# A change to a kernel

A Trainium2 kernel in Tile. Each change is traced through the code before it is run; then its result is given, and at the end why.

## The inputs

From the reference program:

~~~python
kernel_name = 'mk_gnn_preln_d1_gnn_r8_57709c'
_drawn_inputs = setup_inputs
def setup_inputs(seed: int=0):
    np.random.seed(seed)
    _w = jnp.asarray
    def _rec_inputs():
        import jax
        import jax.numpy as jnp
        _gk = jax.random.key(seed)
        x = -0.0003713 + 1 * jax.random.normal(jax.random.fold_in(_gk, 1), (12500, 128), jnp.float32)
        src = jax.random.randint(jax.random.fold_in(_gk, 2), (200000,), 0, 12500, jnp.int32)
        dst = jax.random.randint(jax.random.fold_in(_gk, 3), (200000,), 0, 12500, jnp.int32)
        _o = jnp.argsort(dst, stable=True)
        src = src[_o]
        dst = dst[_o]
        return (x, src, dst)
    x, src, dst = _rec_inputs()
    def _L0_gnn_setup():
        import jax, jax.numpy as jnp
        import numpy as np
        N, E, D, H = (12500, 75000, 128, 512)
        key = jax.random.key(seed)
        ks = jax.random.split(key, 9)
        s = 0.05
        return {'z': jax.random.normal(ks[0], (N, D), dtype=jnp.float32), 'edge_index': jax.random.randint(ks[1], (2, E), 0, N, dtype=jnp.int64), 'Wg': jax.random.normal(ks[2], (D, D), dtype=jnp.float32) * s, 'Ws': jax.random.normal(ks[3], (D, D), dtype=jnp.float32) * s, 'bg': jnp.zeros((D,), dtype=jnp.float32), 'W1': jax.random.normal(ks[4], (D, H), dtype=jnp.float32) * s, 'b1': jnp.zeros((H,), dtype=jnp.float32), 'W2': jax.random.normal(ks[5], (H, H), dtype=jnp.float32) * s, 'b2': jnp.zeros((H,), dtype=jnp.float32), 'W3': jax.random.normal(ks[6], (H, D), dtype=jnp.float32) * s, 'b3': jnp.zeros((D,), dtype=jnp.float32)}
    _L0_gnn_all = _L0_gnn_setup()
    _L0_gnn_in = {k: v for k, v in _L0_gnn_all.items() if k in ('Wg', 'Ws', 'bg', 'W1', 'b1', 'W2', 'b2', 'W3', 'b3')}
    del _L0_gnn_all
    return {'x': x, 'src': src, 'dst': dst, 'L0_gnn_Wg': _L0_gnn_in['Wg'], 'L0_gnn_Ws': _L0_gnn_in['Ws'], 'L0_gnn_bg': _L0_gnn_in['bg'], 'L0_gnn_W1': _L0_gnn_in['W1'], 'L0_gnn_b1': _L0_gnn_in['b1'], 'L0_gnn_W2': _L0_gnn_in['W2'], 'L0_gnn_b2': _L0_gnn_in['b2'], 'L0_gnn_W3': _L0_gnn_in['W3'], 'L0_gnn_b3': _L0_gnn_in['b3']}
def setup_inputs(seed=0):
    import zlib
    import numpy as np
    out = dict(_drawn_inputs(seed))
    spreads = {'L0_gnn_bg': (0.0, 0.1),
     'L0_gnn_b1': (0.0, 0.1),
     'L0_gnn_b2': (0.0, 0.1),
     'L0_gnn_b3': (0.0, 0.1)}
    factors = {}
    for name, (base, spread) in spreads.items():
        noise = np.random.default_rng([zlib.crc32(name.encode()), seed]).standard_normal(out[name].shape)
        drawn = base * np.exp(spread * noise) if base else spread * noise
        out[name] = jnp.asarray(drawn.astype(out[name].dtype))
    for name, factor in factors.items():
        out[name] = (out[name] * factor).astype(out[name].dtype)
    return out
~~~

## The kernel

This version passes the check below. Parts that the changes do not touch are left out, as marked.

~~~python
from contextlib import ExitStack
import concourse.bass as bass
import concourse.tile as tile
from concourse import mybir
from concourse._compat import with_exitstack
F32 = mybir.dt.float32
BF16 = mybir.dt.bfloat16
I32 = mybir.dt.int32
U8 = mybir.dt.uint8
AF = mybir.ActivationFunctionType
ALU = mybir.AluOpType
AX = mybir.AxisListType
PSUM = bass.MemoryType.PSUM
P = 128
EPS = 1e-5
CPR = 16
BLK = 512
PIECE = 11
GRP = 8
NRAW = 10
RAW0 = 256
STEP = 112
AHEAD = 21
LATE = 28
LEAD = 16
QUICK = 1312
SPREAD = 8
EVERY = 8
AT = 3
LANES = "AV-A-SV-AV-A-SVA-"
FROM, UNTIL = 104, 1540
SBUFS = 4
MARGIN = 18
TOGETHER = 4
LOADS = 32
TAB_AT = 19360
WINDOWS = ((0, 144), (1496, 88), (1536, 56), (1552, 40))
W_RAW = 160
W_MAX = max(W_RAW, *(w for _, w in WINDOWS))
TILE_EVERY = 14
PAST = 255
MAY_BE_OFF = 240
SEEN = 656
TOLD = 14
EARLY = 3
NCOPY = 4
GPIECE = 16
GAHEAD = 3
def windowed(ctx, tc, x, src, dst, Wg, Ws, bg, W1, b1, W2, b2, W3, b3, out, flag):
    nc = tc.nc
    N, D = x.shape
    (E,) = src.shape
    H = W1.shape[1]
    HM = H // P
    NT = -(-N // P)
    NP = NT * P
    ROW = CPR * P
    NROW = -(-E // ROW)
    FULL = E // ROW
    REST = E - FULL * ROW
    NCH = -(-E // P)
    LAST = E - (NCH - 1) * P
    NCOL = NROW * CPR
# ... lines 64 to 66 left out
    assert all(c % GRP == 0 for c, _ in WINDOWS) and RAW1 <= WINDOWS[1][0]
    def raw(c):
        return RAW0 <= c < RAW1 and (c - RAW0) % STEP < GRP
    def first(w, span=per):
        return (span - w) // 2
    def window(c):
        if raw(c):
            return per * (c - c % GRP) + first(W_RAW, per * GRP), W_RAW
        w = [w for c0, w in WINDOWS if c0 <= c][-1]
        return per * c + first(w), w
    each = E // N
    spans = [(first(W_RAW, per * GRP) - per * GRP, W_RAW + per * GRP), *((first(w) - per, w + per) for _, w in WINDOWS)]
    off = max(max(-f, f + w) for f, w in spans)
    ahead_of = P + MAY_BE_OFF
    past_end = P * (each + 1) + SEEN
    pad_dst = 2 * N // (PAST + 1) * (PAST + 1) + PAST
    assert each * N == E and pad_dst >= 2 * N - PAST and 0 < NT * P - N < P
    under, over = off + -(-ahead_of // each), off + -(-(SEEN - MAY_BE_OFF) // each)
    assert off + max(under, over) <= PAST
    assert all(under <= n <= N - over or n % (PAST + 1) != PAST for n in range(N))
    lanes = ([], [], [])
    for i, c in enumerate(c for c in range(AT, NCH, EVERY) if FROM <= c < UNTIL and not raw(c)):
        kind = LANES[i % len(LANES)]
        if kind != "-":
            lanes["SAV".index(kind)].append(c)
    apart = sum(lanes, [])
    blocks, n = [], 0
    for w in [BLK] * (N // BLK - 1) + [BLK // 2] + [P] * 2 + [P - 16]:
        blocks.append((n, w))
        n += w
    blocks.append((n, N - n))
    assert 0 < N - n <= P
    dram = ctx.enter_context(tc.tile_pool(name="dram", bufs=1, space=bass.MemoryType.DRAM))
    const = ctx.enter_context(tc.tile_pool(name="const", bufs=1))
    raws = ctx.enter_context(tc.tile_pool(name="raws", bufs=1))
    rows_in = ctx.enter_context(tc.tile_pool(name="rows_in", bufs=AHEAD))
    rows_one = ctx.enter_context(tc.tile_pool(name="rows_one", bufs=SBUFS))
    ps_c = ctx.enter_context(tc.tile_pool(name="ps_c", bufs=1, space=PSUM))
    ps_a = ctx.enter_context(tc.tile_pool(name="ps_a", bufs=2, space=PSUM))
    ps_m = ctx.enter_context(tc.tile_pool(name="ps_m", bufs=3, space=PSUM))
    ps_b = ctx.enter_context(tc.tile_pool(name="ps_b", bufs=1, space=PSUM))
    ps_t = ctx.enter_context(tc.tile_pool(name="ps_t", bufs=1, space=PSUM))
    rsrc = const.tile([P, NRAW, GRP], I32, name="rsrc")
    rdst = const.tile([P, NRAW, GRP], I32, name="rdst")
    for t, a in ((rsrc, src), (rdst, dst)):
        a = a[RAW0 * P : RAW1 * P].rearrange("(u e) -> u e", u=NRAW)[:, : GRP * P]
        for u0, u1 in ((0, 1), (1, NRAW)):
            nc.sync.dma_start(t[:, u0:u1], a[u0:u1].rearrange("u (p k) -> p u k", p=P))
    jp = const.tile([P, P], I32, name="jp")
    nc.gpsimd.iota(jp, pattern=[[1, P]], base=0, channel_multiplier=-1)
    lane_i = const.tile([P, W_MAX], I32, name="lane_i")
    nc.gpsimd.iota(lane_i, pattern=[[1, W_MAX]], base=0, channel_multiplier=0)
    row_i = const.tile([P, NROW], I32, name="row_i")
    nc.gpsimd.iota(row_i, pattern=[[per * CPR, NROW]], base=0, channel_multiplier=0)
    q_i = const.tile([P, CPR], I32, name="q_i")
    nc.gpsimd.iota(q_i, pattern=[[per, CPR]], base=first(WINDOWS[0][1]), channel_multiplier=0)
    raw_rows = []
    for g in range(NRAW):
        t = raws.tile([P, GRP, D], F32, name=f"raw{g}")
        for j in range(GRP):
            nc.gpsimd.indirect_dma_start(
                out=t[:, j, :], out_offset=None, in_=x,
                in_offset=bass.IndirectOffsetOnAxis(ap=rsrc[:, g, j : j + 1], axis=0),
            )
        raw_rows.append(t)
    ident = const.tile([P, P], F32, name="ident")
    nc.vector.tensor_scalar(ident, jp, 0.0, None, op0=ALU.is_equal)
    eps = const.tile([P, 1], F32, name="eps")
    nc.vector.memset(eps, EPS)
    shared = ps_c.tile([P, BLK], F32, name="shared")
    lane, row_f = shared[:, :W_MAX], shared[:, W_MAX : W_MAX + NROW]
    stats_raw = shared[:, BLK - 2 * NRAW * GRP :].rearrange("p (s c) -> p s c", s=2)
    assert W_MAX + NROW + 2 * NRAW * GRP <= BLK
    nc.vector.tensor_copy(lane, lane_i)
    def flat(t):
        return t.rearrange("p a b -> p (a b)")
    htab = dram.tile([NP, D], F32, name="htab")
    bytes_at = dram.tile([ahead_of + NROW * ROW + past_end], U8, name="bytes_at")
    tab = const.tile([P, NP], F32, name="tab")
    scol = const.tile([P, NCOL], I32, name="scol")
    ROWB = 4 * D
    places = [const.tile([NROW, CPR // EVERY, P], I32, name=f"place{i}") for i in range(2)]
    dloc = const.tile([P, NCOL], F32, name="dloc")
    OHS = 3
    oh_bufs = [const.tile([P, GRP, WINDOWS[0][1]], F32, name=f"oh{i}") for i in range(OHS)]
    near = const.tile([P, NRAW, GRP], F32, name="near")
    degs = const.tile([P, NT], F32, name="degs")
    found = const.tile([P, NT], F32, name="found")
    firsts = const.tile([NROW, CPR], F32, name="firsts")
    begins = const.tile([1, NT], I32, name="begins")
    parity = const.tile([P, 2], F32, name="parity")
    for i in range(2):
        nc.vector.tensor_scalar(parity[:, i : i + 1], jp[:, :1], -1.0, float(i * P), op0=ALU.mult, op1=ALU.add)
    def spread(f, k):
        return f[:, :, None].to_broadcast([P, k, D])
    def centre(pool, xt, k, stats, bufs=2):
        nc.vector.tensor_reduce(stats[:, 0], xt, AX.X, ALU.add)
        nc.vector.scalar_tensor_tensor(xt, spread(stats[:, 0], k), -1.0 / D, xt, op0=ALU.mult, op1=ALU.add)
        sq = (pool.tile([P, PIECE, D], F32, name="sq") if bufs > 1 else pool.tile([P, GRP, W_RAW], F32, name="ohr", bufs=1)[:, :, :D])[:, :k]
        if bufs > 1:
            nc.scalar.activation(sq, xt, AF.Square)
        else:
            nc.vector.tensor_tensor(sq, xt, xt, op=ALU.mult)
        nc.vector.tensor_reduce(stats[:, 1], sq, AX.X, ALU.add)
    def factors(stats):
        nc.scalar.activation(stats[:, 1], stats[:, 1], AF.Sqrt, bias=eps, scale=1.0 / D)
        nc.vector.reciprocal(stats[:, 1], stats[:, 1])
    def scale(h, xt, k, stats):
        nc.vector.scalar_tensor_tensor(h, xt, 0.0, spread(stats[:, 1], k), op0=ALU.max, op1=ALU.mult)
    with tc.tile_pool(name="setup", bufs=1) as sp, tc.tile_pool(name="ln", bufs=2) as ln:
        def indices(name, a, pad, keep):
            r = sp.tile([NROW, ROW], I32, name="idx_raw")
            nc.vector.memset(r, pad)
            even = FULL // 16 * 16
            for s0, s1 in ((0, even), (even, FULL)):
                if s1 > s0:
                    nc.scalar.dma_start(r[s0:s1, :], a[s0 * ROW : s1 * ROW].rearrange("(p e) -> p e", e=ROW))
            nc.scalar.dma_start(r[FULL : FULL + 1, :REST], a[FULL * ROW : E].rearrange("(p e) -> p e", p=1))
            if name == "src":
                some = r.rearrange("r (q p) -> r q p", p=P)[:, AT::EVERY]
                for to, step, first_at in zip(places, (ROWB, 4), (0, TAB_AT)):
                    nc.vector.tensor_scalar(to, some, float(step), float(first_at), op0=ALU.mult, op1=ALU.add)
            else:
                r8 = flat(oh_bufs[0]).bitcast(U8)[:NROW, :ROW]
                nc.scalar.copy(r8, r.bitcast(U8).rearrange("r (e b) -> r e b", b=4)[:, :, 0])
                end = ahead_of + NROW * ROW
                nc.scalar.dma_start(bytes_at[ahead_of:end].rearrange("(r e) -> r e", e=ROW), r8)
                past = flat(oh_bufs[1]).bitcast(U8)[:1, : max(ahead_of, past_end)]
                nc.vector.memset(past, PAST)
                nc.scalar.dma_start(bytes_at[:ahead_of].rearrange("(o e) -> o e", o=1), past[:, :ahead_of])
                nc.scalar.dma_start(bytes_at[end:].rearrange("(o e) -> o e", o=1), past[:, :past_end])
            rf = sp.tile([NROW, ROW], F32, name="idx_f")
            nc.vector.tensor_copy(rf, r)
            if name == "dst":
                nc.vector.tensor_copy(firsts, rf.rearrange("r (q p) -> r q p", p=P)[:, :, 0])
            for q0 in range(0, CPR, 4):
                p = ps_m.tile([P, 4, P], F32, name="pm")
                for q in range(4):
                    nc.tensor.transpose(p[:, q, :NROW], rf[:, (q0 + q) * P : (q0 + q + 1) * P], ident[:NROW, :NROW])
                keep(q0, p[:, :, :NROW].rearrange("p q r -> p r q"))
        def by_row(t):
            return t.rearrange("p (r q) -> p r q", q=CPR)
        def keep_src(q0, p):
            nc.vector.tensor_copy(by_row(scol)[:, :, q0 : q0 + 4], p)
        def keep_dst(q0, p):
            nc.vector.tensor_tensor(
                by_row(dloc)[:, :, q0 : q0 + 4], p, by_row(low)[:, :, q0 : q0 + 4], op=ALU.subtract
            )
        pieces = [(0, 4), (4, PIECE - 4)] + [(t, min(PIECE, NT - t)) for t in range(PIECE, NT, PIECE)]
        for i, (t0, k) in enumerate(pieces):
            xt = ln.tile([P, PIECE, D], F32, name="xt", bufs=3)
# ... lines 218 to 226 left out
            stats = ps_a.tile([P, BLK], F32, name="agg")[:, : 2 * k].rearrange("p (s t) -> p s t", s=2)
            xt = xt[:, :k]
            centre(ln, xt, k, stats)
            factors(stats)
            h = ln.tile([P, PIECE, D], F32, name="h", bufs=2)
            scale(h[:, :k], xt, k, stats)
            nc.sync.dma_start(htab[t0 * P : (t0 + k) * P, :].rearrange("(t p) d -> p t d", p=P), h[:, :k])
        low = sp.tile([P, NCOL], F32, name="low")
        nc.vector.tensor_copy(row_f, row_i)
        nc.vector.tensor_tensor(
            by_row(low), row_f[:, :, None].to_broadcast([P, NROW, CPR]), q_i[:, None, :].to_broadcast([P, NROW, CPR]),
            op=ALU.add,
        )
# ... lines 240 to 243 left out
        steps, at = (t[:, RAW0:RAW1].rearrange("p (u k) -> p u k", k=STEP) for t in (dloc, low))
        nc.vector.tensor_copy(near, steps[:, :, :GRP])
        nc.vector.scalar_tensor_tensor(
            steps[:, :, :GRP], rdst, float(first(WINDOWS[0][1]) - first(W_RAW, per * GRP)),
            at[:, :, :1].to_broadcast([P, NRAW, GRP]), op0=ALU.add, op1=ALU.subtract,
        )
    wg = const.tile([P, D], F32, name="wg")
    nc.scalar.dma_start(wg, Wg)
    ws = const.tile([P, D], F32, name="ws")
    nc.scalar.dma_start(ws, Ws)
    w1 = const.tile([P, H], F32, name="w1")
    nc.scalar.dma_start(w1, W1)
    w2 = const.tile([P, HM, H], F32, name="w2")
    nc.scalar.dma_start(w2, W2.rearrange("(k p) f -> p k f", p=P))
    w3 = const.tile([P, HM, D], F32, name="w3")
    nc.scalar.dma_start(w3, W3.rearrange("(k p) f -> p k f", p=P))
    bgc = const.tile([P, 1], F32, name="bgc")
    nc.scalar.dma_start(bgc, bg.rearrange("(p o) -> p o", o=1))
    b1c = const.tile([P, HM], F32, name="b1c")
    b2c = const.tile([P, HM], F32, name="b2c")
# ... lines 264 to 266 left out
    b3c = const.tile([P, 1], F32, name="b3c")
    nc.scalar.dma_start(b3c, b3.rearrange("(p o) -> p o", o=1))
    hbytes = htab.rearrange("n d -> (n d)").bitcast(U8)
    tbytes = tab.bitcast(U8)
    ident_ones = const.tile([P, 1], F32, name="ident_ones")
    nc.vector.memset(ident_ones, 1.0)
    ed = ctx.enter_context(tc.tile_pool(name="ed", bufs=3))
    ml = ctx.enter_context(tc.tile_pool(name="ml", bufs=2))
    rows_t, ohs, acc = {}, {}, {}
    class pe:
        def matmul(*a, **k):
            tc.keep_in_program_order(nc.tensor.matmul(*a, **k))
        def transpose(*a, **k):
            tc.keep_in_program_order(nc.tensor.transpose(*a, **k))
    def sp_dma(*a):
        tc.keep_in_program_order(nc.sync.dma_start(*a))
    def gather(c):
        r = rows_in.tile([P, D], F32, name="rows")
        nc.gpsimd.indirect_dma_start(
            out=r, out_offset=None, in_=htab,
            in_offset=bass.IndirectOffsetOnAxis(ap=scol[:, c : c + 1], axis=0),
        )
        rows_t[c] = r
    def offsets(lane, c, p0):
        step, first_at = (4, TAB_AT) if lane else (ROWB, 0)
        r, q = divmod(c, CPR)
        kind = (mybir.EngineType.SP, mybir.EngineType.Activation, mybir.EngineType.DVE)[lane]
        loads, vs = nc.values_load_multi_w_load_instructions(
            places[min(lane, 1)][r : r + 1, q // EVERY, p0 : p0 + LOADS], engines=[kind], min_val=first_at,
            max_val=first_at + (N - 1) * step,
            skip_runtime_bounds_check_because="src holds rows of x, as the indirect DMAs take it to",
        )
        for ld in loads:
            if lane == 2 and last:
                tc.add_manual_dep(
                    ld.ins, last[0].ins.name,
                    mybir.DependencyInfo(mybir.DependencyClass.NoSync, mybir.DependencyReason.DATA), reason="issue_after",
                )
            tc.keep_in_program_order(ld)
        return enumerate(vs, p0)
    def row_loads(lane):
        for c in lanes[lane]:
            r = rows_one.tile([P, D], F32, name="srows")
            rows_t[c] = r
            rb = r.bitcast(U8)
            for p0 in range(0, P, LOADS):
                for p, v in offsets(lane, c, p0):
                    sp_dma(rb[p : p + 1, :], hbytes[bass.ds(v, ROWB)].rearrange("(o b) -> o b", o=1))
                    if (p + 1) % TOGETHER == 0:
                        yield
    columns, last = {}, []
    def column_copies(lane):
        copy = nc.scalar.copy if lane == 1 else nc.vector.tensor_copy
        for c in lanes[lane]:
            t = ed.tile([P, P], F32, name=f"cols{lane}", bufs=2)
            columns[c] = t
            tb = t.bitcast(U8)
            for p0 in range(0, P, LOADS):
                for p, v in offsets(lane, c, p0):
                    done = tc.keep_in_program_order(copy(tb[:, 4 * p : 4 * p + 4], tbytes[:, bass.ds(v - TAB_AT, 4)]))
                    if lane == 2:
                        last[:] = [done]
                    if (p + 1) % (TOGETHER if lane == 1 else LOADS) == 0:
                        yield
    def turn(c):
        pt = ps_m.tile([P, 4, P], F32, name="pm")
        pe.transpose(pt[:, 0, :], columns.pop(c), ident)
        r = ed.tile([P, D], F32, name="turned", bufs=3)
        act.copy(r, pt[:, 0, :])
        rows_t[c] = r
    class act:
        def activation(*a, **k):
            tc.keep_in_program_order(nc.scalar.activation(*a, **k))
        def copy(*a):
            tc.keep_in_program_order(nc.scalar.copy(*a))
    def raw_stats(i):
        return stats_raw[:, :, i * GRP : (i + 1) * GRP]
    def raw_scaled(i):
        h = raw_rows[i]
        scale(h, h, GRP, raw_stats(i))
        for j in range(GRP):
            rows_t[RAW0 + i * STEP + j] = h[:, j]
    nearby, newest = {}, []
    def onehot(g):
        k = min(GRP, NCH - g * GRP)
        lo, w = window(g * GRP)
        is_raw = raw(g * GRP)
        oh = ed.tile([P, GRP, W_RAW], F32, name="ohr", bufs=1) if is_raw else oh_bufs[g % OHS]
        newest[:] = [nc.vector.tensor_tensor(
            oh[:, :k, :w], lane[:, None, :w].to_broadcast([P, k, w]),
            dloc[:, g * GRP : g * GRP + k][:, :, None].to_broadcast([P, k, w]), op=ALU.is_equal,
        )]
        ohs[g] = oh
    def told_begins():
        less = flat(ed.tile([P, GRP, W_RAW], F32, name="ohr", bufs=1)).bitcast(U8)
        less = less[:NROW, : NT * CPR].rearrange("r (t q) -> r t q", q=CPR)
        nc.vector.scalar_tensor_tensor(
            less, firsts[:, None, :].to_broadcast([NROW, NT, CPR]), 1.0 / P,
            lane[:NROW, :NT, None].to_broadcast([NROW, NT, CPR]), op0=ALU.mult, op1=ALU.is_lt,
        )
        many = degs[:NROW, :]
        nc.vector.tensor_reduce(many, less, AX.X, ALU.add)
        p = flat(ps_m.tile([P, 4, P], F32, name="pm"))
        pe.matmul(p[:1, :NT], ident_ones[:NROW], many, start=True, stop=True)
        nc.vector.tensor_scalar(begins, p[:1, :NT], float(P), float(ahead_of - P - MAY_BE_OFF), op0=ALU.mult, op1=ALU.add)
    told = {}
    def seen(t):
        if t % TOLD == 0:
            u = min(t + TOLD, NT)
            loads, vs = nc.values_load_multi_w_load_instructions(
                begins[:1, t:u], engines=[mybir.EngineType.SP], min_val=0, max_val=NCH * P,
                skip_runtime_bounds_check_because="a count of chunks is at most the number of chunks",
            )
            for ld in loads:
                tc.keep_in_program_order(ld)
            told.update(enumerate(vs, t))
        w = ed.tile([P, SEEN], U8, name="nearby", bufs=4)
        at_v = bytes_at[bass.ds(told.pop(t), (P - 1) * each + SEEN)]
        sp_dma(w, bass.AP(tensor=at_v.tensor, offset=at_v.offset, ap=[[each, P], [1, SEEN]]))
        nearby[t] = w
    def tallied(t):
        w = nearby.pop(t)
        done = nc.vector.tensor_scalar(
            w, w, parity[:, t % 2 : t % 2 + 1], None, op0=ALU.is_equal, op1=ALU.add, accum_out=found[:, t : t + 1]
        )
        if newest:
            tc.add_manual_dep(
# ... lines 394 to 400 left out
    def checked():
        u = dloc[:, RAW0:RAW1].rearrange("p (u k) -> p u k", k=STEP)
        wide = WINDOWS[0][1]
# ... lines 404 to 409 left out
        ext = const.tile([P, 2, k], F32, name="ext")
# ... lines 411 to 418 left out
        worst = const.tile([P, 2], F32, name="worst")
# ... lines 420 to 422 left out
    def outside(worst):
        k = N - (NT - 1) * P
        nc.vector.tensor_reduce(worst[:, 1:], found[:, : NT - 1], AX.X, ALU.add)
        nc.vector.tensor_tensor(worst[:k, 1:], worst[:k, 1:], found[:k, NT - 1 :], op=ALU.add)
        p = flat(ps_m.tile([P, 4, P], F32, name="pm"))
        pe.matmul(p[:1, :2], ident_ones, worst, start=True, stop=True)
        missed = const.tile([1, 1], F32, name="missed")
        nc.vector.tensor_scalar(missed, p[:1, 1:2], float(E), None, op0=ALU.not_equal)
        nc.vector.tensor_tensor(flag, p[:1, :1], missed, op=ALU.max)
# ... lines 432 to 438 left out
    def count(b):
        n, m = blocks[b]
        t0, t1 = n // P, -(-(n + m) // P)
        dg = flat(ps_m.tile([P, 4, P], F32, name="pm"))
        for t in range(t0, t1):
            pe.transpose(dg[:, (t - t0) * P : (t - t0 + 1) * P], degs[:, t : t + 1].to_broadcast([P, P]), ident)
        rd = ml.tile([P, BLK], F32, name="rd", bufs=2)
        nc.vector.tensor_copy(rd[:, :m], dg[:, n - t0 * P : n - t0 * P + m])
        rds[b] = rd
    across = [[c for c in reach[b] if c in reach[b + 1]] for b in range(len(blocks) - 1)] + [[]]
    inside = [[c for c in cs if c not in across[b] and (b == 0 or c not in across[b - 1])] for b, cs in enumerate(reach)]
    assert all(sum(c in cs for cs in across + inside) == 1 for c in range(NCH))
    edge = {}
    def edge_span(b):
        spans = [window(c) for c in across[b]]
        return min(lo for lo, _ in spans), max(lo + w for lo, w in spans)
    def add(c):
        rows, oh = rows_t.pop(c), ohs[c // GRP][:, c % GRP]
# ... lines 457 to 459 left out
        if c in across[b]:
            e0, e1 = edge_span(b)
            if c == across[b][0]:
                edge[b] = ps_b.tile([P, BLK], F32, name="edge")
# ... lines 464 to 467 left out
            if c == across[b][-1]:
                sums = ed.tile([P, 288], F32, name="sums", bufs=4)
# ... lines 470 to 473 left out
        if b not in acc:
            acc[b] = ps_a.tile([P, BLK], F32, name="agg")
# ... lines 476 to 482 left out
    edges = {}
    def merged(b, mT):
        n, m = blocks[b]
        rd = rds.pop(b)
        parts = []
        if inside[b]:
            spans = [window(c) for c in inside[b]]
            parts.append((max(min(lo for lo, _ in spans), n), min(max(lo + w for lo, w in spans), n + m), acc[b], n))
        for e in (b - 1, b):
            if e >= 0 and across[e]:
                e0, e1 = edge_span(e)
                parts.append((max(e0, n), min(e1, n + m), edges[e], e0))
        cuts = sorted({a for a0, a1, _, _ in parts for a in (a0, a1)})
        for a0, a1 in zip(cuts, cuts[1:]):
            over = [t[:, a0 - o : a1 - o] for p0, p1, t, o in parts if p0 <= a0 and a1 <= p1]
            out = mT[:, a0 - n : a1 - n]
            s = over[0]
            for t in over[1:]:
                nc.vector.tensor_tensor(out, s, t, op=ALU.add)
                s = out
            nc.vector.tensor_tensor(out, s, rd[:, a0 - n : a1 - n], op=ALU.mult)
    owns, xss, stores = {}, {}, []
    def own(s):
        n0 = s * BLK
        k = -(-min(BLK, N - n0) // P)
        hb = ml.tile([P, BLK // P, D], F32, name="xb")
        sp_dma(hb[:, :k], htab[n0 : n0 + k * P, :].rearrange("(t p) d -> p t d", p=P))
        owns[s] = hb
    def own_turned(s):
        k = -(-min(BLK, N - s * BLK) // P)
        hb = owns.pop(s)
        pt = ps_t.tile([P, BLK // P, P], F32, name="pt")
        for t in range(k):
            pe.transpose(pt[:, t, :], hb[:, t, :], ident)
        act.copy(tab[:, s * BLK : s * BLK + k * P], pt[:, :k, :].rearrange("p t n -> p (t n)"))
    def own_part(b):
        n0, n = blocks[b]
        whole = n // P
        if n == BLK:
            xb = ml.tile([P, BLK // P, D], F32, name="xb")
        else:
            xb = ml.tile([P, -(-n // P), D], F32, name=f"xs{b}", bufs=1)
        if whole:
            sp_dma(xb[:, :whole, :], x[n0 : n0 + whole * P, :].rearrange("(t p) d -> p t d", p=P))
        if n > whole * P:
            sp_dma(xb[: n - whole * P, whole, :], x[n0 + whole * P : n0 + n, :])
        xss[b] = xb
    mTs, h0s, h1s, h2s, h3s = {}, {}, {}, {}, {}
    def costs(b):
        n = blocks[b][1]
        return n, 4 * (n / 2400 + 0.003), 0.5 + n / 1200
    def wide(b):
        return (P, 2) if blocks[b][1] <= P else (BLK, 1)
    def mean(b):
        n, mm, hop = costs(b)
        yield 0, 0
        mTs[b] = ml.tile([P, BLK], F32, name="mT", bufs=1)
        merged(b, mTs[b])
    def part0(b):
        n, mm, hop = costs(b)
        n0 = blocks[b][0]
        yield mm, 0
        p0 = flat(ps_m.tile([P, 4, P], F32, name="pm"))
        pe.matmul(p0[:, :n], ws, tab[:, n0 : n0 + n], start=True, stop=False)
        yield mm, n / 90
        pe.matmul(p0[:, :n], wg, mTs.pop(b)[:, :n], start=False, stop=True)
        h0s[b] = ml.tile([P, BLK], F32, name="h0", bufs=1)
        act.activation(h0s[b][:, :n], p0[:, :n], AF.Relu, bias=bgc)
    def part1(b, spread):
        n, mm, hop = costs(b)
        size, bufs = wide(b)
        h0, h1s[b] = h0s.pop(b), ml.tile([P, HM, size], F32, name=f"h1_{size}", bufs=bufs)
        for m in range(HM):
            if spread and m > 1:
                yield 0, 0
            yield mm, hop if m == 0 else 0
            p1 = flat(ps_m.tile([P, 4, P], F32, name="pm"))
            pe.matmul(p1[:, :n], w1[:, m * P : (m + 1) * P], h0[:, :n], start=True, stop=True)
            act.activation(h1s[b][:, m, :n], p1[:, :n], AF.Tanh, bias=b1c[:, m : m + 1])
    def part2(b):
        n, mm, hop = costs(b)
        size, bufs = wide(b)
        if n == BLK:
            own_part(b)
        h1, h2s[b] = h1s.pop(b), ml.tile([P, HM, size], F32, name=f"h2_{size}", bufs=bufs)
        for m in range(HM):
            p2 = flat(ps_m.tile([P, 4, P], F32, name="pm"))
            for kk in range(HM):
                yield mm, hop if m == 0 and kk == HM - 1 else 0
                pe.matmul(
                    p2[:, :n], w2[:, kk, m * P : (m + 1) * P], h1[:, kk, :n], start=(kk == 0), stop=(kk == HM - 1)
                )
            act.activation(h2s[b][:, m, :n], p2[:, :n], AF.Tanh, bias=b2c[:, m : m + 1])
    def part3(b):
        n, mm, hop = costs(b)
        h2 = h2s.pop(b)
        p3 = flat(ps_m.tile([P, 4, P], F32, name="pm"))
        for kk in range(HM):
            yield mm, hop if kk == HM - 1 else 0
            pe.matmul(p3[:, :n], w3[:, kk, :], h2[:, kk, :n], start=(kk == 0), stop=(kk == HM - 1))
        h3s[b] = ml.tile([P, BLK], F32, name="h3", bufs=1)
        act.activation(h3s[b][:, :n], p3[:, :n], AF.Identity, bias=b3c)
    def part4(b):
        n0, (n, mm, hop) = blocks[b][0], costs(b)
        k, whole = -(-n // P), n // P
        rest = n - whole * P
        xb, h3 = xss.pop(b), h3s.pop(b)
        yield k * 0.225, hop
        po = ps_t.tile([P, BLK // P, P], F32, name="pt")
        for t in range(k):
            r = min(P, n - t * P)
            pe.transpose(po[:r, t, :], h3[:, t * P : t * P + r], ident)
        o = ml.tile([P, BLK // P, D], F32, name="o")
        if whole:
            nc.vector.tensor_tensor(o[:, :whole], po[:, :whole], xb[:, :whole], op=ALU.add)
            stores.append((at, out[n0 : n0 + whole * P, :].rearrange("(t p) d -> p t d", p=P), o[:, :whole, :]))
        if rest:
            nc.vector.tensor_tensor(o[:rest, whole], po[:rest, whole], xb[:rest, whole], op=ALU.add)
            stores.append((at, out[n0 + whole * P : n0 + n, :], o[:rest, whole, :]))
    def one_by_one(*parts):
        for part in parts:
            yield from part()
    def layers(b, prev, older):
        part = lambda f, *a: lambda: f(*a)
        of = lambda block, *parts: [] if block is None else [part(f, block) for f in parts]
        if reach[b][-1] + LEAD < QUICK:
            return one_by_one(
                part(mean, b), *of(older, part3), part(part0, b), *of(prev, part2), *of(older, part4),
                part(part1, b, True),
            )
        return one_by_one(
            *of(older, part3), *of(prev, part2), *of(older, part4), *of(prev, part3, part4),
            part(mean, b), part(part0, b), part(part1, b, False), *of(b, part2, part3, part4),
        )
    order = [c for c in range(NCH) if not raw(c) and c not in apart]
    def load_times(lane):
        use = [sum(o < c for o in order) for c in lanes[lane]]
        if not use:
            return
        step = (use[-1] - use[0]) // max(1, len(use) - 1)
        use = [max(FROM - 46 + MARGIN, use[0] - step), *use] if lane else [use[0] - step * k for k in range(SBUFS - 1, 0, -1)] + use
        if lane == 0:
            use = [max(u, FROM // 2 + 7 * step // 8 * i) for i, u in enumerate(use)]
        some = LOADS if lane == 2 else TOGETHER
        for i in range(len(lanes[lane])):
            for k in range(P // some):
                yield max(1, use[i] + (use[i + 1] - use[i]) * k * some // P - (0, MARGIN, MARGIN + GRP)[lane])
    loading = [
        (column_copies(i) if i else row_loads(0), list(load_times(i))) for i in range(len(lanes))
    ]
    turns = sorted((max(1, sum(o < c for o in order) - MARGIN // 2), c) for c in sum(lanes[1:], []))
    work, done, nxt, behind = [], 0, 0, 0
    ngrp = -(-NCH // GRP)
    now = at = 0
    def store(upto):
        while stores and stores[0][0] <= upto:
            sp_dma(*stores.pop(0)[1:])
    def soonest():
        two = work[: 2 if len(work) > 1 and work[1][3] < work[0][3] and work[0][4] else 1]
        return min(two, key=lambda w: max(w[2], now), default=None)
    def go_on(w):
        nonlocal now
        if w:
            now = max(now, w[2]) + w[1]
            w[1:4] = *next(w[0], (None, 0)), w[3] + 1
            w[2] += now
            if w[1] is None:
                work.remove(w)
    nown = -(-N // BLK)
    own(0)
    own(1)
# ... lines 654 to 660 left out
    counted = 0
    for c in range(NCH):
        g = c // GRP
        at = c
        store(c if c >= QUICK else c - LATE)
        if c % GRP == 0 and g + 2 < ngrp:
            onehot(g + 2)
            if raw((g + 2) * GRP):
                raw_scaled(((g + 2) * GRP - RAW0) // STEP)
            copies, times = loading[2]
# ... lines 671 to 675 left out
            if 2 <= g < 2 + NRAW:
                centre(ed, raw_rows[g - 2], GRP, raw_stats(g - 2), bufs=1)
            if g == 2 + NRAW:
                factors(stats_raw)
        while c % GRP == GRP // 2 and counted < len(blocks) and reach[counted][-1] // GRP <= g + (c >= QUICK):
            count(counted)
            counted += 1
        while nxt < len(order) and nxt < behind + AHEAD:
            gather(order[nxt])
            nxt += 1
        if not raw(c) and c not in apart:
# ... lines 687 to 728 left out
def general(ctx, tc, x, src, dst, Wg, Ws, bg, W1, b1, W2, b2, W3, b3, out):
    nc = tc.nc
    N, D = x.shape
    (E,) = src.shape
    H = W1.shape[1]
    HM = H // P
    assert D == P and H % P == 0
    NT = -(-N // P)
    NP = NT * P
    TAIL = N - (NT - 1) * P
    NR = NP + P
    ROW = CPR * P
    NROW = -(-E // ROW)
    FULL = E // ROW
    REST = E - FULL * ROW
    NGROUP = -(-E // (NCOPY * P))
    assert NROW <= P and NT <= P and TAIL < P and REST
    dram = ctx.enter_context(tc.tile_pool(name="g_dram", bufs=1, space=bass.MemoryType.DRAM))
    const = ctx.enter_context(tc.tile_pool(name="g_const", bufs=1))
    keep = ctx.enter_context(tc.tile_pool(name="g_keep", bufs=1))
    htab = dram.tile([NP, D], F32, name="htab")
    agg = [dram.tile([NR, D], F32, name=f"agg{j}") for j in range(NCOPY)]
    jp = const.tile([P, P], I32, name="jp")
    nc.gpsimd.iota(jp, pattern=[[1, P]], base=0, channel_multiplier=-1)
    ident = const.tile([P, P], F32, name="ident")
    nc.vector.tensor_scalar(ident, jp, 0.0, None, op0=ALU.is_equal)
    before = const.tile([P, P], F32, name="before")
    nc.vector.tensor_scalar(before, jp, 0.0, None, op0=ALU.is_lt)
    lane_i = const.tile([P, P], I32, name="lane_i")
    nc.gpsimd.iota(lane_i, pattern=[[1, P]], base=0, channel_multiplier=0)
    lane = const.tile([P, P], BF16, name="lane")
    nc.vector.tensor_copy(lane, lane_i)
    spare_i = const.tile([P, 1], I32, name="spare_i")
    nc.gpsimd.iota(spare_i, pattern=[[1, 1]], base=NP, channel_multiplier=1)
    spare = const.tile([P, 1], F32, name="spare")
    nc.vector.tensor_copy(spare, spare_i)
    eps = const.tile([P, 1], F32, name="eps")
# ... lines 766 to 768 left out
    for i, (t0, nt) in enumerate(pieces):
        xt = keep.tile([P, nt, D], F32, name=f"x{i}")
        rows = min(N - t0 * P, nt * P)
# ... lines 772 to 778 left out
    cols_pool = tc.tile_pool(name="g_cols", bufs=1)
    cols = cols_pool.__enter__()
    setup = tc.tile_pool(name="g_setup", bufs=1)
    sp = setup.__enter__()
    raw = {}
    for name, a, pad in (("src", src, 0), ("dst", dst, N)):
        r = sp.tile([NROW, ROW], I32, name=f"{name}_raw")
# ... lines 786 to 791 left out
        raw[name] = r
    wg = const.tile([P, D], F32, name="wg")
    nc.scalar.dma_start(wg, Wg)
    ws = const.tile([P, D], F32, name="ws")
    nc.scalar.dma_start(ws, Ws)
    w1 = const.tile([P, H], F32, name="w1")
    nc.scalar.dma_start(w1, W1)
    w2 = const.tile([P, HM, H], F32, name="w2")
    nc.scalar.dma_start(w2, W2.rearrange("(k p) f -> p k f", p=P))
    w3 = const.tile([P, HM, D], F32, name="w3")
    nc.scalar.dma_start(w3, W3.rearrange("(k p) f -> p k f", p=P))
    bgc = const.tile([P, 1], F32, name="bgc")
    nc.scalar.dma_start(bgc, bg.rearrange("(p o) -> p o", o=1))
    b1c = const.tile([P, HM], F32, name="b1c")
    b2c = const.tile([P, HM], F32, name="b2c")
# ... lines 807 to 809 left out
    b3r = const.tile([P, D], F32, name="b3r")
    nc.scalar.dma_start(b3r, bass.AP(tensor=b3.tensor, offset=b3.offset, ap=[[0, P], [1, D]]))
    ZC = NR * D // P // 9
    zero = sp.tile([P, ZC], F32, name="zero")
# ... lines 814 to 819 left out
    NCOL = NROW * CPR
    dcol = cols.tile([P, NROW, CPR], F32, name="dcol")
    scol = cols.tile([P, NROW, CPR], I32, name="scol")
    ps_tr = tc.tile_pool(name="g_ps_tr", bufs=2, space=PSUM)
    pst = ps_tr.__enter__()
    for name, col in (("src", scol), ("dst", dcol)):
        rf = sp.tile([NROW, ROW], F32, name=f"{name}_f", tag="rf")
        nc.vector.tensor_copy(rf, raw[name])
        for q0 in range(0, CPR, 4):
            p = pst.tile([P, 4, P], F32, name="tr")
# ... lines 830 to 834 left out
    to_spare = cols.tile([P, NCOL], F32, name="to_spare")
    nc.vector.tensor_scalar(to_spare, dcol, -1.0, spare, op0=ALU.mult, op1=ALU.add)
    dint = sp.tile([P, NCOL], I32, name="dint")
    nc.vector.tensor_copy(dint, dcol)
    part = sp.tile([P, NCOL], I32, name="part")
    nc.vector.tensor_scalar(part, dint, P - 1, None, op0=ALU.bitwise_and)
    dlow = cols.tile([P, NCOL], BF16, name="dlow")
    nc.vector.tensor_copy(dlow, part)
    part2 = sp.tile([P, NCOL], I32, name="part2", tag="part")
    nc.vector.tensor_scalar(part2, dint, 7, None, op0=ALU.logical_shift_right)
    dhigh = cols.tile([P, NCOL], BF16, name="dhigh")
    nc.vector.tensor_copy(dhigh, part2)
    hT = []
    with tc.tile_pool(name="g_ln", bufs=2) as ln:
        for i, (t0, nt) in enumerate(pieces):
            st = ln.tile([P, GPIECE, 6], F32, name="st")
            mv = ln.tile([P, GPIECE, 2], F32, name="mv")
# ... lines 852 to 854 left out
            rstd = ln.tile([P, GPIECE], F32, name="rstd")
            shift = ln.tile([P, GPIECE], F32, name="shift")
# ... lines 857 to 861 left out
            h = ln.tile([P, GPIECE, D], F32, name="h")
# ... lines 863 to 867 left out
            ht = keep.tile([P, nt * P], F32, name=f"hT{i}")
            for a in range(0, nt, 4):
                k = min(4, nt - a)
                p = pst.tile([P, 4, P], F32, name="tr")
# ... lines 872 to 880 left out
    rdeg = keep.tile([P, NT], F32, name="rdeg")
    G = NCOPY
    with (
        tc.tile_pool(name="g_ed", bufs=2) as ed,
        tc.tile_pool(name="g_ed_in", bufs=GAHEAD + 1) as ed_in,
        tc.tile_pool(name="g_ps_b", bufs=2, space=PSUM) as ps_b,
        tc.tile_pool(name="g_ps_s", bufs=2, space=PSUM) as ps_s,
        tc.tile_pool(name="g_ps_d", bufs=1, space=PSUM) as ps_d,
    ):
        deg = ps_d.tile([P, NT], F32, name="deg")
        def gather(g):
            rows = ed_in.tile([P, G, D], F32, name="rows")
            for j in range(G):
                c = g * G + j
                nc.gpsimd.indirect_dma_start(
                    out=rows[:, j, :], out_offset=None, in_=htab,
                    in_offset=bass.IndirectOffsetOnAxis(ap=scol[:, c : c + 1], axis=0),
                )
            return rows
        def add(g, rows):
            cs = slice(g * G, (g + 1) * G)
            across = ps_b.tile([P, G, P], F32, name="across")
# ... lines 903 to 905 left out
            same = ed.tile([P, G, P], F32, name="same")
# ... lines 907 to 909 left out
            dup = ed.tile([P, G, P], F32, name="dup")
            nc.vector.tensor_tensor(dup, same, before[:, None, :].to_broadcast([P, G, P]), op=ALU.mult)
            cnt = ed.tile([P, G], F32, name="cnt")
            nc.vector.tensor_reduce(cnt, dup, AX.X, ALU.add)
            off = ed.tile([P, G], F32, name="off")
            nc.vector.scalar_tensor_tensor(off, cnt, 0.0, to_spare[:, cs], op0=ALU.is_gt, op1=ALU.mult)
            idx = ed.tile([P, G], I32, name="idx", bufs=4)
            nc.vector.tensor_tensor(idx, off, dcol[:, cs], op=ALU.add)
            sums = ps_s.tile([P, G, D], F32, name="sums")
            for j in range(G):
                nc.tensor.matmul(sums[:, j, :], same[:, j, :], rows[:, j, :], start=True, stop=True)
            sums_sb = ed.tile([P, G, D], F32, name="sums_sb", bufs=4)
# ... lines 922 to 927 left out
            low = ed.tile([P, G, P], BF16, name="low")
# ... lines 929 to 932 left out
            high = ed.tile([P, G, NT], BF16, name="high")
# ... lines 934 to 950 left out
    with (
        tc.tile_pool(name="g_ml_in", bufs=3) as ml_in,
        tc.tile_pool(name="g_ml", bufs=2) as ml,
        tc.tile_pool(name="g_ps_t", bufs=2, space=PSUM) as ps_t,
        tc.tile_pool(name="g_ps_m", bufs=4, space=PSUM) as ps_m,
        tc.tile_pool(name="g_ps_o", bufs=2, space=PSUM) as ps_o,
    ):
        for t0 in range(0, NT, 4):
# ... lines 959 to 961 left out
            parts = ml_in.tile([P, NCOPY, 4, D], F32, name="parts")
# ... lines 963 to 967 left out
            mean = ml.tile([P, 4, D], F32, name="mean")
            nc.vector.tensor_tensor(mean[:, :k], parts[:, 0, :k], parts[:, 1, :k], op=ALU.add)
            other = ml.tile([P, 4, D], F32, name="other")
# ... lines 971 to 975 left out
            pt = ps_t.tile([P, 4, P], F32, name="pt")
            for t in range(k):
                nc.tensor.transpose(pt[:, t, :], mean[:, t, :], ident)
            mT = ml.tile([P, 4 * P], F32, name="mT")
            nc.vector.tensor_copy(mT[:, :n], pt[:, :k, :].rearrange("p t n -> p (t n)"))
            p0 = ps_m.tile([P, 4 * P], F32, name="pm")
            nc.tensor.matmul(p0[:, :n], ws, hT[i][:, a * P : a * P + n], start=True, stop=False)
            nc.tensor.matmul(p0[:, :n], wg, mT[:, :n], start=False, stop=True)
            h0 = ml.tile([P, 4 * P], F32, name="h0")
            nc.scalar.activation(h0[:, :n], p0[:, :n], AF.Relu, bias=bgc)
            h1 = ml.tile([P, HM, 4 * P], F32, name="h1")
            for m in range(HM):
                p1 = ps_m.tile([P, 4 * P], F32, name="pm")
                nc.tensor.matmul(p1[:, :n], w1[:, m * P : (m + 1) * P], h0[:, :n], start=True, stop=True)
                nc.scalar.activation(h1[:, m, :n], p1[:, :n], AF.Tanh, bias=b1c[:, m : m + 1])
            h2 = ml.tile([P, HM, 4 * P], F32, name="h2")
            for m in range(HM):
                p2 = ps_m.tile([P, 4 * P], F32, name="pm")
# ... lines 994 to 999 left out
            po = ps_o.tile([P, 4, D], F32, name="po")
# ... lines 1001 to 1006 left out
            o = ml.tile([P, 4, D], F32, name="o")
# ... lines 1008 to 1015 left out
def gnn_kernel(ctx: ExitStack, tc: tile.TileContext, *args):
    nc = tc.nc
    keep = ctx.enter_context(tc.tile_pool(name="flags", bufs=1))
    flag = keep.tile([1, 1], I32, name="flag")
    with ExitStack() as inner:
        windowed(inner, tc, *args, flag)
    outside = nc.values_load(flag, min_val=0, max_val=P)
    with tc.If(outside > 0):
        with ExitStack() as inner:
            general(inner, tc, *args)
_INS = [
# ... lines 1027 to 1029 left out
_OUTS = [((12500, 128), "float32")]
def kernel(**inputs):
# ... lines 1032 to 1038 left out
    for name in _INS:
        a = _np.ascontiguousarray(inputs[name])
        arrays[f"in_{name}_dram"] = a
        args.append(nc.dram_tensor(f"in_{name}_dram", a.shape, _mybir.dt.from_np(a.dtype), kind="ExternalInput").ap())
    for i, (shape, dtype) in enumerate(_OUTS):
        dt = _mybir.dt.from_np(_np.dtype(dtype))
        args.append(nc.dram_tensor(f"out_{i}_dram", shape, dt, kind="ExternalOutput").ap())
# ... lines 1046 to 1051 left out
~~~

## The check

Each version is built for the chip and then run in the instruction-level simulator with its race detector on. The run must end, and the outputs must be finite and agree with the reference within bounds. A version can fail by a data race, a semaphore race, a deadlock, NaN or inf, wrong values, a read of memory that it has not written, or a refusal by the build. The simulator fills memory that was never written with NaN and refuses most reads of bytes that still belong to an earlier tile. Tile gives a tile its slot at its first write; tiles of one tag take their slots in the order in which the code first writes them, while other ready work may be reordered; a deadlock over slots is found when the kernel is built. The race detector takes semaphore waits and drains, with what follows from them, as order. Queue order serves between TensorE's matmuls and transposes, except in the row-tile case below; on another engine it does not order a compute instruction's write after an earlier compute instruction's read, whatever the distance. It also counts as data races, when nothing orders them, two engines on one PSUM bank and 32-partition quadrant, reads included; two matmuls from different row tiles of one tiling mode into one bank and quadrant; and two Pool instructions in which different Q7 cores both read or both write the same 16 partitions, the cores being counted from each operand's start partition. A wait on an engine's compute instruction covers its earlier compute instructions. Most reads of SBUF or PSUM bytes last written under another tensor's name are refused, padding included.

## Change 1, to the kernel above

~~~diff
--- before.py
+++ after.py
@@ -15,19 +15,19 @@
 EPS = 1e-5
 CPR = 16
 BLK = 512
-PIECE = 11
+PIECE = 10
 GRP = 8
 NRAW = 10
 RAW0 = 256
 STEP = 112
-AHEAD = 21
+AHEAD = 12
 LATE = 28
 LEAD = 16
 QUICK = 1312
 SPREAD = 8
-EVERY = 8
+EVERY = 4
 AT = 3
-LANES = "AV-A-SV-AV-A-SVA-"
+SHARES = 22, 72, 112
 FROM, UNTIL = 104, 1540
 SBUFS = 4
 MARGIN = 18
@@ -85,10 +85,14 @@
     assert off + max(under, over) <= PAST
     assert all(under <= n <= N - over or n % (PAST + 1) != PAST for n in range(N))
     lanes = ([], [], [])
-    for i, c in enumerate(c for c in range(AT, NCH, EVERY) if FROM <= c < UNTIL and not raw(c)):
-        kind = LANES[i % len(LANES)]
-        if kind != "-":
-            lanes["SAV".index(kind)].append(c)
+    slots = [c for c in range(AT, NCH, EVERY) if FROM <= c < UNTIL and not raw(c)]
+    owed = [0.5 * n for n in SHARES] + [0.5 * (len(slots) - sum(SHARES))]
+    for c in slots:
+        owed = [o + n for o, n in zip(owed, [*SHARES, len(slots) - sum(SHARES)])]
+        kind = max(range(4), key=lambda k: owed[k])
+        owed[kind] -= len(slots)
+        if kind < 3:
+            lanes[kind].append(c)
     apart = sum(lanes, [])
     blocks, n = [], 0
     for w in [BLK] * (N // BLK - 1) + [BLK // 2] + [P] * 2 + [P - 16]:
@@ -112,13 +116,15 @@
         a = a[RAW0 * P : RAW1 * P].rearrange("(u e) -> u e", u=NRAW)[:, : GRP * P]
         for u0, u1 in ((0, 1), (1, NRAW)):
             nc.sync.dma_start(t[:, u0:u1], a[u0:u1].rearrange("u (p k) -> p u k", p=P))
-    jp = const.tile([P, P], I32, name="jp")
+    setup = tc.tile_pool(name="setup", bufs=1)
+    sp = setup.__enter__()
+    jp = sp.tile([P, P], I32, name="jp")
     nc.gpsimd.iota(jp, pattern=[[1, P]], base=0, channel_multiplier=-1)
-    lane_i = const.tile([P, W_MAX], I32, name="lane_i")
+    lane_i = sp.tile([P, W_MAX], I32, name="lane_i")
     nc.gpsimd.iota(lane_i, pattern=[[1, W_MAX]], base=0, channel_multiplier=0)
-    row_i = const.tile([P, NROW], I32, name="row_i")
+    row_i = sp.tile([P, NROW], I32, name="row_i")
     nc.gpsimd.iota(row_i, pattern=[[per * CPR, NROW]], base=0, channel_multiplier=0)
-    q_i = const.tile([P, CPR], I32, name="q_i")
+    q_i = sp.tile([P, CPR], I32, name="q_i")
     nc.gpsimd.iota(q_i, pattern=[[per, CPR]], base=first(WINDOWS[0][1]), channel_multiplier=0)
     raw_rows = []
     for g in range(NRAW):
@@ -173,7 +179,7 @@
         nc.vector.reciprocal(stats[:, 1], stats[:, 1])
     def scale(h, xt, k, stats):
         nc.vector.scalar_tensor_tensor(h, xt, 0.0, spread(stats[:, 1], k), op0=ALU.max, op1=ALU.mult)
-    with tc.tile_pool(name="setup", bufs=1) as sp, tc.tile_pool(name="ln", bufs=2) as ln:
+    with tc.tile_pool(name="ln", bufs=2) as ln:
         def indices(name, a, pad, keep):
             r = sp.tile([NROW, ROW], I32, name="idx_raw")
             nc.vector.memset(r, pad)
@@ -247,6 +253,7 @@
             steps[:, :, :GRP], rdst, float(first(WINDOWS[0][1]) - first(W_RAW, per * GRP)),
             at[:, :, :1].to_broadcast([P, NRAW, GRP]), op0=ALU.add, op1=ALU.subtract,
         )
+    setup.__exit__(None, None, None)
     wg = const.tile([P, D], F32, name="wg")
     nc.scalar.dma_start(wg, Wg)
     ws = const.tile([P, D], F32, name="ws")
@@ -268,6 +275,10 @@
     nc.scalar.dma_start(b3c, b3.rearrange("(p o) -> p o", o=1))
     hbytes = htab.rearrange("n d -> (n d)").bitcast(U8)
     tbytes = tab.bitcast(U8)
+    tbits = tab.bitcast(I32)
+    first_only = const.tile([P, 2], I32, name="first_only")
+    nc.vector.memset(first_only[:, :1], -1)
+    nc.vector.memset(first_only[:, 1:], 0)
     ident_ones = const.tile([P, 1], F32, name="ident_ones")
     nc.vector.memset(ident_ones, 1.0)
     ed = ctx.enter_context(tc.tile_pool(name="ed", bufs=3))
@@ -303,6 +314,8 @@
                     mybir.DependencyInfo(mybir.DependencyClass.NoSync, mybir.DependencyReason.DATA), reason="issue_after",
                 )
             tc.keep_in_program_order(ld)
+        if lane:
+            vs = [v.with_bounds(min_val=first_at, max_val=first_at + (N - 1) * step, guaranteed_mod_val=0, out_of_modulus=4) for v in vs]
         return enumerate(vs, p0)
     def row_loads(lane):
         for c in lanes[lane]:
@@ -315,23 +328,38 @@
                     if (p + 1) % TOGETHER == 0:
                         yield
     columns, last = {}, []
-    def column_copies(lane):
-        copy = nc.scalar.copy if lane == 1 else nc.vector.tensor_copy
-        for c in lanes[lane]:
-            t = ed.tile([P, P], F32, name=f"cols{lane}", bufs=2)
+    def column_copies():
+        for c in lanes[1]:
+            t = ed.tile([P, P], F32, name="cols1", bufs=2)
             columns[c] = t
             tb = t.bitcast(U8)
             for p0 in range(0, P, LOADS):
-                for p, v in offsets(lane, c, p0):
-                    done = tc.keep_in_program_order(copy(tb[:, 4 * p : 4 * p + 4], tbytes[:, bass.ds(v - TAB_AT, 4)]))
-                    if lane == 2:
-                        last[:] = [done]
-                    if (p + 1) % (TOGETHER if lane == 1 else LOADS) == 0:
+                for p, v in offsets(1, c, p0):
+                    tc.keep_in_program_order(nc.scalar.copy(tb[:, 4 * p : 4 * p + 4], tbytes[:, bass.ds(v - TAB_AT, 4)]))
+                    if (p + 1) % TOGETHER == 0:
                         yield
+    def column_pairs():
+        for c in lanes[2]:
+            t = ed.tile([P, P], F32, name="cols2", bufs=3)
+            columns[c] = t
+            bits = t.bitcast(I32)
+            for p0 in range(0, P, LOADS):
+                at_v = dict(offsets(2, c, p0))
+                for p in range(p0, p0 + LOADS, 2):
+                    a, b = (tbits[:, bass.ds((at_v[q] - TAB_AT) // 4, 1)] for q in (p, p + 1))
+                    last[:] = [tc.keep_in_program_order(nc.vector.scalar_tensor_tensor(
+                        bits[:, p : p + 2], first_only, a, b.to_broadcast([P, 2]), op0=ALU.bitwise_and, op1=ALU.bitwise_xor
+                    ))]
+                if p0 + LOADS == P:
+                    both = bits.rearrange("p (j t) -> p j t", t=2)
+                    last[:] = [tc.keep_in_program_order(nc.vector.tensor_tensor(
+                        both[:, :, 0], both[:, :, 0], both[:, :, 1], op=ALU.bitwise_xor
+                    ))]
+                yield
     def turn(c):
         pt = ps_m.tile([P, 4, P], F32, name="pm")
         pe.transpose(pt[:, 0, :], columns.pop(c), ident)
-        r = ed.tile([P, D], F32, name="turned", bufs=3)
+        r = ed.tile([P, D], F32, name="turned", bufs=4)
         act.copy(r, pt[:, 0, :])
         rows_t[c] = r
     class act:
@@ -536,7 +564,8 @@
     def mean(b):
         n, mm, hop = costs(b)
         yield 0, 0
-        mTs[b] = ml.tile([P, BLK], F32, name="mT", bufs=1)
+        size, bufs = wide(b)
+        mTs[b] = ml.tile([P, size], F32, name=f"mT_{size}", bufs=bufs)
         merged(b, mTs[b])
     def part0(b):
         n, mm, hop = costs(b)
@@ -546,7 +575,8 @@
         pe.matmul(p0[:, :n], ws, tab[:, n0 : n0 + n], start=True, stop=False)
         yield mm, n / 90
         pe.matmul(p0[:, :n], wg, mTs.pop(b)[:, :n], start=False, stop=True)
-        h0s[b] = ml.tile([P, BLK], F32, name="h0", bufs=1)
+        size, bufs = wide(b)
+        h0s[b] = ml.tile([P, size], F32, name=f"h0_{size}", bufs=bufs)
         act.activation(h0s[b][:, :n], p0[:, :n], AF.Relu, bias=bgc)
     def part1(b, spread):
         n, mm, hop = costs(b)
@@ -580,7 +610,8 @@
         for kk in range(HM):
             yield mm, hop if kk == HM - 1 else 0
             pe.matmul(p3[:, :n], w3[:, kk, :], h2[:, kk, :n], start=(kk == 0), stop=(kk == HM - 1))
-        h3s[b] = ml.tile([P, BLK], F32, name="h3", bufs=1)
+        size, bufs = wide(b)
+        h3s[b] = ml.tile([P, size], F32, name=f"h3_{size}", bufs=bufs)
         act.activation(h3s[b][:, :n], p3[:, :n], AF.Identity, bias=b3c)
     def part4(b):
         n0, (n, mm, hop) = blocks[b][0], costs(b)
@@ -628,7 +659,7 @@
             for k in range(P // some):
                 yield max(1, use[i] + (use[i + 1] - use[i]) * k * some // P - (0, MARGIN, MARGIN + GRP)[lane])
     loading = [
-        (column_copies(i) if i else row_loads(0), list(load_times(i))) for i in range(len(lanes))
+        (loads, list(load_times(i))) for i, loads in enumerate((row_loads(0), column_copies(), column_pairs()))
     ]
     turns = sorted((max(1, sum(o < c for o in order) - MARGIN // 2), c) for c in sum(lanes[1:], []))
     work, done, nxt, behind = [], 0, 0, 0
~~~

### Trace

**Step 1. Hunks in order.**
- `PIECE` 11→10, `AHEAD` 21→12, `EVERY` 8→4; `SHARES` replaces `LANES`: `xt`, `sq`, `h`, `rows`, `places`.
- Lane assignment: 22, 72 and 112 chunks for SP, ACT and DVE.
- `setup` opens early and holds `jp`, `lane_i`, `row_i`, `q_i`.
- `ln` opens alone; `setup.__exit__` follows it.
- New `tbits` and `first_only` (I32, columns -1 and 0).
- `offsets` adds `with_bounds(... out_of_modulus=4)` for lanes 1 and 2.
- `column_copies` serves lane 1 only; new `column_pairs`, tag `cols2`, bufs 3.
- `turned` bufs 3→4.
- `mT`, `h0`, `h3` get tags by `wide(b)`.
- `loading` names the three generators.

**Step 2. Lanes and `places`.** E = 200000, ROW = 2048, NROW = 98, NCH = 1563. Candidates are c = 107, 111, …, 1539, which is 359 chunks. Each of the 10 raw groups of 8 holds two with c % 4 = 3, leaving 339 slots, of which 133 stay with `gather`. The increments 22+72+112+133 sum to 339, the amount subtracted per trip. First trip: `owed` = 33, 108, 168, 199.5, kind 3, so chunk 107 is gathered. Second trip: 55, 180, 280, −6.5, so chunk 111 goes to DVE. `some = ...[:, AT::EVERY]` takes q = 3, 7, 11, 15, matching `CPR // EVERY` = 4. Chunk 111: r = 6, q = 15, index 3. Chunk 1539: r = 96, q = 3, index 0, inside the 97 full rows. Indices agree.

**Step 3. The `setup` pool.** Is a moved tile read after `setup.__exit__`? `jp` is read by `ident` and `parity`, `lane_i` by `tensor_copy(lane, lane_i)`, `row_i` and `q_i` by the `low` lines; all stand before the exit. The later users (`onehot`, `told_begins`, `tallied`) read `lane` and `parity`, which live in `ps_c` and `const`. `ln` closes before `setup`, so the nesting is kept. Printed reads are all inside the pool's life.

**Step 4. Does `TAB_AT` still hold?** `const` loses `jp` (512 B), `lane_i` (640 B), `row_i` (392 B) and `q_i` (64 B) ahead of `tab`, while `TAB_AT = 19360` is unchanged. `places[1]` holds `src*4 + TAB_AT`, and both readers subtract it again: `tbytes[:, bass.ds(v - TAB_AT, 4)]` and `(at_v[q] - TAB_AT) // 4`. The expression is relative to `tab`, so it equals 4·src or src wherever `tab` lies. For src = 0 it gives column 0, for src = 12499 column 12499 < NP = 12544. 19360 = 4·4840, so the modulus claim is true and the division is exact. As written, the constant cancels.

**Step 5. Arithmetic of `column_pairs`.** The instruction computes `(first_only & a) ^ b` over two columns. Column p gets (0xFFFFFFFF & a) ^ b = a ^ b; column p+1 gets (0 & a) ^ b = b. After p0 = 96, `both[:, :, 0] ^= both[:, :, 1]` gives a ^ b ^ b = a in the 64 even columns. Trips p = 0, 62 and 126 write columns 0–1, 62–63 and 126–127, so all 128 are written before the final XOR and before `turn` transposes the tile. The Trainium skill, "DVE: scalar operands, raw-bit mode, write accounting and state across instructions", states that in raw-bit mode AND and XOR are exact on the 32-bit lane and a 4-byte pointer scalar arrives as raw bits. The values therefore come out bit-exact. `first_only` is written by two VectorE memsets under its own name before the loop. The final XOR reads what the preceding VectorE instruction wrote; these are tile accesses outside any critical section, so Tile places the semaphore.

**Step 6. Legality of the new operands.** Both ops are bitwise and all four operands are I32 in SBUF, starting at partition 0, so the two tensor inputs and the pointer scalar share a quadrant. `a` and `b` start at multiples of 4 bytes by step 4. What is new in kind: `a` is a pointer scalar at a register-held offset, and `b` is a register-offset input broadcast with step 0, two registers in one instruction. The old lane used one register offset on a stream input. Whether the builder accepts a register address on the scalar operand, the Trainium skill does not say. This stays an open build risk that no printed line settles.

**Step 7. Does a lane read a column of `tab` not yet written?** src is uniform over 0..12499, so all of `tab` is needed. `own_turned` writes it. The first copy time is `use[0] - MARGIN` with `use[0] = max(FROM - 46 + MARGIN, first − step)`. For lane 1 this is at least 76 − 18 = 58. For lane 2 it is at least 76 − 26 = 50. These floors are unchanged, but with the first lane-2 chunk at 111 and a step near 11 the start is about 110 − 11 − 26 = 73, above the floor. The calls to `own_turned` and the rest of `add`, `checked`, `kernel` and `tallied` are left out. On the printed lines the start stays at or after the old floor.

**Step 8. Slots.** Lane 2 chunks lie about 13 chunks apart, roughly 6 in `order` units: order has 1563 − 80 − 206 = 1277 entries, and about 1150 fall in the range over 112 chunks gives about 10, which corrects the 6 and agrees with step 7. A `cols2` tile is filled from `use[i] − 26` to `use[i+1] − 26`, so it starts about 36 before its use, and is released by `turn` at use − 9. Its life is about 27 units against a spacing of 10: 2.7 live, three slots, tight under uneven spacing. The copies of tile i+3 start at use(i+2) − 26, about use(i) − 6, after the turn of tile i at use(i) − 9. With two short gaps the write would wait for a later PE transpose while holding the lane's later kept copies; the one-hots are issued two groups ahead, which gives slack. `cols1`: spacing 16, start use − 34, release use − 9, life 25, two slots suffice. `turned`: 184 turns over about 1150 units, life 9, about 1.5 live on average; a burst of chunks 4 apart needs about 3 to 4 of the four slots. `rows`: `nxt < behind + AHEAD` and `bufs=AHEAD` change together. The `_128` tags of `mT`, `h0`, `h3` get two slots and the `_512` tags keep one, so no tag loses a slot; each slice `[:, :n]` has n ≤ size.

**Step 9. Space.** Per partition, growth: `places` +2048, `cols2` +512, `turned` +512, three `_128` tags +3072, `first_only` +32, total 6176 B. Shrink: `rows` −4608, the four iota tiles −1632, total 6240 B. The main phase is 64 B smaller. In the setup phase `ln` loses 7 × 512 B and `rows` 4608 B against +2048 B. PSUM: `stats` needs 2k = 20 columns, no new bank.

**Step 10. Forecast.** No certain fault appears in the printed lines. Ranked possibilities: a build refusal of the register-offset pointer scalar or of SBUF space (step 6, 9), then a slot deadlock on `cols2` or `turned` (step 8). The riskiest new access is `tbits[:, bass.ds((at_v[q] - TAB_AT) // 4, 1)]`, closed in range and alignment by the `with_bounds` line, with the values restored by the final `bitwise_xor`. The version is expected to pass.

Verdict before the run: it passes the check (chance of passing: 62 in 100).

### Result

The version passed the check. It also gave the right result on a Trainium2 chip.

## Why change 1 passed

A near version deadlocked:

~~~text
DeadlockException: Deadlock detected!
Tile h0_84087 (needed by I-84088, InstActivation from kernel.py::364) is waiting for a slot of tag 'h0' (without tag= or offset=, a tile's tag is its name) of pool 'ml' (bufs=1); all of that tag's slots are held by h0_84083.
Tile pm_84101 (needed by I-84102, InstMatmult from kernel.py::286) is waiting for a slot of tag 'pm' (without tag= or offset=, a tile's tag is its name) of pool 'ps_m' (bufs=3); all of that tag's slots are held by pm_84075, pm_84090, pm_84098.
[cut]
~~~

From that version to this one (the hunks that bear on the fault; 7 others are left out):

~~~diff
--- before.py
+++ after.py
@@ -572,5 +576,6 @@
         yield mm, n / 90
         pe.matmul(p0[:, :n], wg, mTs.pop(b)[:, :n], start=False, stop=True)
-        h0s[b] = ml.tile([P, BLK], F32, name="h0", bufs=1)
+        size, bufs = wide(b)
+        h0s[b] = ml.tile([P, size], F32, name=f"h0_{size}", bufs=bufs)
         act.activation(h0s[b][:, :n], p0[:, :n], AF.Relu, bias=bgc)
     def part1(b, spread):
~~~

The weakest place was the slot count of `h0`. `soonest` may advance two entries of `work`, so two blocks' layers interleave, while `pe` and `act` hold TensorE and ScalarE to program order. A block's `h0` is released only after all four `part1` matmuls have read it, and each takes a `pm` slot that a later Tanh activation frees.

In the near version `h0` had one slot. h0_84087 waited for h0_84083, which stopped ScalarE at I-84088, and pm_84101 found all three `pm` slots held. Likely pm_84075 is the later block's `p0`, and pm_84090 and pm_84098 are the earlier block's first two `p1` tiles. Their activations stand behind the stalled one, so the third matmul never starts and h0_84083 is never released.

`ml.tile([P, size], F32, name=f"h0_{size}", bufs=bufs)` gives blocks of at most 128 rows two slots. These are the last four blocks (128, 128, 112, 100), likely the ones in the message. The rule comes from the check and the message: a tile takes its slot at its first write and waits while all slots of its tag are held.

The kernel before the change also had `bufs=1`. It was likely protected by an emission order without this overlap, set partly in left-out lines. This line alone on the near version: not run.

The trace in hindsight. The forecast was right, but it missed the deciding line. Step 8 dismissed the `_128` tags with "no tag loses a slot" and never traced the two-block interleave of `soonest`. Step 10 ranked `cols2`, `turned` and the `tbits` access as the risks; the printed part of the message names `h0` and `pm`. Steps 4 and 5 carried the values correctly.

Step 7 says "a step near 11" and "110 − 11 − 26 = 73"; the recount is 111 − 10 − 26 = 75, still above the floor of 50. Step 7 also rested on the left-out `own_turned` calls.

The result settles step 6 (register-offset scalar built, and right on the chip), the space of step 9 and the `cols2` and `turned` slots.

To carry over. When a change retimes a kernel that interleaves two blocks on engines held to program order, check each one-slot tag: if the second block's write is emitted before the first block's last read, follow whether those reads need slots that only instructions behind the stalled write can free.
